# A change to a kernel

A Trainium2 kernel in Tile. Each change is traced through the code before it is run; then its result is given, and at the end why.

## The inputs

The reference program's inputs, by name, type and shape:

~~~text
x: float32 [3327, 256]
adj: float32 [3327, 3327]
L0_gnn_W1: float32 [64, 256]
L0_gnn_W2: float32 [64, 64]
L0_gnn_W3: float32 [64, 256]
L0_gnn_U1: float32 [2, 256, 256]
L0_gnn_U2: float32 [2, 256, 256]
L0_gnn_ln_g: float32 [256]
L0_gnn_ln_b: float32 [256]
L1_gnn_W_proj: float32 [256, 256]
L1_gnn_b_proj: float32 [256]
L1_gnn_W_gcn: float32 [256, 256]
L1_gnn_b_gcn: float32 [256]
L2_gnn_W: float32 [256, 256]
L2_gnn_a: float32 [512]
L3_gnn_W: float32 [256, 256]
L3_gnn_a: float32 [512, 1]
~~~

## The kernel

This version passes the check below. Parts that the changes do not touch are left out, as marked.

~~~python
import math
from contextlib import ExitStack
import concourse.bass as bass
import concourse.tile as tile
from concourse import bass_isa, mybir
from concourse.masks import make_identity
from concourse._compat import with_exitstack
F32 = mybir.dt.float32
BF16 = mybir.dt.bfloat16
I32 = mybir.dt.int32
U8 = mybir.dt.uint8
I8 = mybir.dt.int8
# ... lines 13 to 17 left out
P = 128
N = 3327
NT = 26
NP = NT * P
LAST = N - (NT - 1) * P
D = 256
DA = 64
XW = D + 2
HB = NT // 2
QB = [range(0, 7), range(7, 14), range(14, 20), range(20, 26)]
SUB = 1664
ROUNDS = 5
ON_ACT = [2, 1, 1, 2, 1]
JB = 4
FG = 3
# ... lines 33 to 43 left out
GROUP = 3
# ... lines 45 to 72 left out
):
# ... lines 74 to 77 left out
    dram = ctx.enter_context(tc.tile_pool(name="dram", bufs=1, space=DRAM))
# ... lines 79 to 102 left out
        st = small.tile([P, 6], F32, name="bn_st")
# ... lines 104 to 135 left out
        nc.vector.scalar_tensor_tensor(val, eq, t, val, ALU.mult, ALU.add, accum_out=accum)
    zz_d = dram.tile([NP, D], F32, name="zz_d")
    xf_d = dram.tile([NP, D], F32, name="xf_d")
    xf2_d = dram.tile([NP, D], F32, name="xf2_d")
    def layer0_general(l0):
        wp = l0.enter_context(tc.tile_pool(name="l0w", bufs=1))
# ... lines 142 to 145 left out
        tp = l0.enter_context(tc.tile_pool(name="l0t", bufs=2))
        sp = l0.enter_context(tc.tile_pool(name="l0s", bufs=2))
# ... lines 148 to 154 left out
        u1s = wp.tile([P, 2, 2, D], F32, name="u1s")
        u2s = wp.tile([P, 2, 2, D], F32, name="u2s")
# ... lines 157 to 160 left out
        kt = wp.tile([P, NP], F32, name="kt")
        def x_tile(name):
            return xp.tile([P, NT, XW], F32, tag="x", name=name)
        h = x_tile("h0")
# ... lines 165 to 169 left out
        for it in range(NT):
# ... lines 171 to 178 left out
        for it in range(NT):
# ... lines 180 to 182 left out
        def neighbours(s, it, xf):
            acc = ps_bufs["pool"].tile([P, XW], F32, tag="acc", name="acc")
            w = XW if s == 0 else D
            for hb in range(2):
                blk = ap_.tile([P, HB, P], F32, tag="blk", name="blk")
                nc.sync.dma_start(blk, adj_t[it, :, hb * HB : (hb + 1) * HB, :])
                if it // HB == hb:
                    nc.gpsimd.tensor_tensor(blk[:, it % HB, :], blk[:, it % HB, :], ident, ALU.add)
                for j in range(HB):
                    jc = hb * HB + j
                    nc.tensor.matmul(
                        acc[:, :w], blk[:, j, :], xf[:, jc, :w], start=(jc == 0), stop=(jc == NT - 1)
                    )
            if s == 0:
                nc.vector.reciprocal(rr[:, it : it + 1], acc[:, D : D + 1])
            row = tp.tile([P, D], F32, tag="xf_row", name="xf_row")
            nc.scalar.mul(row, acc[:, :D], rr[:, it : it + 1])
            if s == 0:
                nc.sync.dma_start(xf_d[it * P : (it + 1) * P, :], row)
            return row_t(row, tp, "xft", GROUP + 1)
        def probabilities(s, it, xa):
# ... lines 204 to 215 left out
            for c0, cw in CHUNKS:
                pl = ps_big()
# ... lines 218 to 229 left out
        def nucleus(ps_, on_act, between):
# ... lines 231 to 236 left out
            base = sp.tile([P, GROUP], F32, tag="base", name="base")
# ... lines 238 to 254 left out
            def take(c):
# ... lines 256 to 305 left out
        xa, xf = h, h
        groups = [list(range(i, min(i + GROUP, NT))) for i in range(0, NT, GROUP)]
        for s in range(2):
            xa_next = x_tile("xa1") if s == 0 else None
            if s == 1:
                xf = x_tile("xf1")
                nc.sync.dma_start(xf[:, :, :D], xf_d.rearrange("(t p) d -> p t d", p=P))
            for tiles in groups:
# ... lines 314 to 321 left out
                for i, it in enumerate(tiles):
# ... lines 323 to 325 left out
                        base = tp.tile([P, D], F32, tag="base", name="base_row")
                        nc.sync.dma_start(base, zz_d[it * P : (it + 1) * P, :])
                    norm = keep_nucleus(ps_[i], t[:, i : i + 1])
# ... lines 329 to 348 left out
            xa = xa_next
    def layers123_general(g):
        psum = g.enter_context(tc.tile_pool(name="psum_g", bufs=1, space=PSUM))
        ps_bufs.update(pool=psum, big=2, small=2)
        res = g.enter_context(tc.tile_pool(name="res", bufs=1))
# ... lines 354 to 358 left out
        wps = load_kxn(w_proj, "wps", res)
        wgs = load_kxn(w_gcn, "wgs", res)
        g_b = bcast_row(ln_g, D, "g_b", res)
        b_b = bcast_row(ln_b, D, "b_b", res)
        bp = res.tile([P, 2], F32, name="bp")
        nc.sync.dma_start(bp, b_proj.rearrange("(c p) -> p c", p=P))
        bg = bcast_row(b_gcn, D, "bg", res)
        def weights_of(w, a, name):
# ... lines 367 to 370 left out
            for c in range(2):
                for k in range(2):
                    junk = work.tile([P, D], F32, tag="junk_w", bufs=1, name="junk_w")
                    nc.vector.scalar_tensor_tensor(
                        junk, t[:, c, :D], 1.0, ab[:, k * D : (k + 1) * D], ALU.mult, ALU.mult,
                        accum_out=t[:, c, D + k : D + k + 1],
# ... lines 377 to 401 left out
        for span in spans:
# ... lines 403 to 410 left out
        for span in spans:
# ... lines 412 to 424 left out
            for k, it in enumerate(span):
                ht = normed_t(xs[:, it, :], mv1, rstd, k)
                ps = ps_small()
                for m in range(2):
                    for c in range(2):
                        nc.tensor.matmul(
                            ps[:, m * P : (m + 1) * P], wps[:, c, m * P : (m + 1) * P], ht[:, c, :],
# ... lines 432 to 434 left out
                for m in range(2):
                    nc.scalar.activation(h2[:, m, :], ps[:, m * P : (m + 1) * P], AF.Tanh, bias=bp[:, m : m + 1])
                ps = ps_small()
                for c in range(2):
                    nc.tensor.matmul(ps[:, :D], h2[:, c, :], wgs[:, c, :], start=(c == 0), stop=(c == 1))
                nc.scalar.copy(gw[:, it, :D], ps[:, :D])
# ... lines 441 to 445 left out
        def load_adj_rows(pool, it, **kw):
            t = pool.tile([P, NP], F32, tag="adj", name="adj_rows", **kw)
# ... lines 448 to 453 left out
        with tc.tile_pool(name="l1g", bufs=2) as lg, tc.tile_pool(name="l1g1", bufs=1) as lg1:
            for it in range(NT):
                ar = load_adj_rows(lg, it)
                fl = lg1.tile([P, NP], F32, tag="fl", name="fl")
# ... lines 458 to 467 left out
                junk = lg1.tile([P, NP], BF16, tag="junk", name="junk")
                nc.vector.memset(t, 2.0**-126)
                for r in range(30):
# ... lines 471 to 478 left out
                    nc.vector.tensor_scalar(junk, fl, cand, None, ALU.is_ge, ALU.add, accum_out=cnt)
                    nc.vector.scalar_tensor_tensor(cnt, cnt, float(TOP_K), cand, ALU.is_ge, ALU.mult)
                    nc.vector.tensor_tensor(t, t, cnt, ALU.max)
                def ties(val):
                    above = small.tile([P, 1], F32, name="above")
                    nc.vector.tensor_scalar(junk, val, t, None, ALU.is_gt, ALU.add, accum_out=above)
# ... lines 485 to 487 left out
                eq = lg1.tile([P, NP], BF16, tag="eq", name="eq")
                cs = lg1.tile([P, NP], F32, tag="cs", name="cs")
# ... lines 490 to 493 left out
        def attention(xin, w, eye, finish):
# ... lines 495 to 497 left out
            for span in spans:
                mv = stats_tile("mv_a")
                for k, it in enumerate(span):
                    stats_of(mv[:, k, :], xin[:, it, :])
                rstd = rstd_of(mv, "rstd_a", len(span))
                for k, it in enumerate(span):
# ... lines 504 to 509 left out
                    nc.scalar.copy(wh[:, it, :D], ps[:, :D])
                    nc.vector.tensor_copy(sd[:, it, :], ps[:, D : D + 2])
            with tc.tile_pool(name="att", bufs=2) as at, tc.tile_pool(name="att1", bufs=1) as at1:
                dk = at1.tile([P, NP], F32, name="dk")
                for quad in QUADS:
                    pb = ps_big()
                    for k, jc in enumerate(quad):
                        nc.tensor.transpose(
                            pb[:, k * P : (k + 1) * P], sd[:, jc, 1:2].to_broadcast([P, P]), ident
                        )
                    nc.scalar.copy(dk[:, quad[0] * P : (quad[-1] + 1) * P], pb[:, : len(quad) * P])
# ... lines 521 to 526 left out
                if not eye:
# ... lines 528 to 537 left out
                    nc.scalar.copy(whsum, ps[:, :D])
                def rows_ahead(span):
                    n = len(span)
                    top = at.tile([P, 4], F32, tag="top", name="top")
                    for k, it in enumerate(span):
                        pos = at.tile([P, NP], U8, tag="pos", name="pos_rows")
                        nc.sync.dma_start(pos, pos_d[it])
                        junk = at.tile([P, NP], BF16, tag="junk", bufs=1, name="junk")
                        nc.vector.tensor_tensor_reduce(
                            junk[:, :N], pos[:, :N], dk[:, :N], 1.0, 0.0, ALU.mult, ALU.max,
                            accum_out=top[:, k : k + 1],
                        )
                    nc.vector.tensor_scalar(top[:, :n], top[:, :n], low, None, ALU.add)
                    s, d = (sd[:, span[0] : span[-1] + 1, q] for q in range(2))
# ... lines 552 to 562 left out
                    for q in range(2):
# ... lines 564 to 568 left out
                        nc.scalar.copy(out_[:, q, : n * P], pb[:, : n * P])
                    return out_
                sb = rows_ahead(spans[0])
                for i, span in enumerate(spans):
                    n = len(span)
# ... lines 574 to 576 left out
                    for j0 in range(0, NT, JB):
                        nj = min(JB, NT - j0)
                        blk = at.tile([P, 4, JB, P], F32, tag="blk", bufs=3, name="blk_a")
                        nc.sync.dma_start(
                            blk[:, :n, :nj, :],
                            adj_t[span[0] : span[-1] + 1, :, j0 : j0 + nj, :].rearrange("t p j i -> p t j i"),
                        )
                        for j in range(nj):
                            jc = j0 + j
                            if eye and jc in span:
                                k = jc - span[0]
                                nc.vector.tensor_tensor(blk[:, k, j, :], blk[:, k, j, :], ident, ALU.max)
                            e1 = at.tile([P, 4 * P], F32, tag="e1", bufs=3, name="e1")
                            e2 = at.tile([P, 4 * P], F32, tag="e2", bufs=3, name="e2")
                            nc.scalar.activation(e1[:, :m], sb[:, 0, :m], AF.Exp, bias=sd[:, jc, 1:2])
                            nc.scalar.activation(e2[:, :m], sb[:, 1, :m], AF.Exp, bias=d2[:, jc : jc + 1])
                            nc.vector.tensor_tensor(e1[:, :m], e1[:, :m], e2[:, :m], ALU.max)
                            e1v = e1.rearrange("p (t i) -> p t i", t=4)[:, :n, :]
# ... lines 595 to 597 left out
                            for k in range(n):
                                nc.tensor.matmul(
                                    pos_[k], e1[:, k * P : (k + 1) * P], wh[:, jc, :],
                                    start=(jc == 0), stop=(jc == NT - 1),
                                )
                        if j0 == 2 * JB and i + 1 < len(spans):
                            sb_next = rows_ahead(spans[i + 1])
                    for k, it in enumerate(span):
# ... lines 606 to 636 left out
    pos_d = dram.tile([NT, P, NP], U8, name="pos_d")
    sign_d = dram.tile([NT, P, NT, P], I8, name="sign_d")
    spans = [list(range(i, min(i + 4, NT))) for i in range(0, NT, 4)]
    minus_half = const.tile([P, 1], F32, name="minus_half")
    nc.vector.memset(minus_half, -0.5)
    def layers(fast):
# ... lines 643 to 645 left out
        big = fast.enter_context(tc.tile_pool(name="big", bufs=1, reuse_waits="tile"))
        psf = fast.enter_context(tc.tile_pool(name="psum_f", bufs=1, space=PSUM))
        def ps_wide():
            return psf.tile([P, 2 * 512], F32, tag="wide", bufs=2, name="ps_wide")
        def ps_acc():
            return psf.tile([P, 512], F32, tag="acc", name="ps_acc0")
# ... lines 652 to 655 left out
        def slot(tag, shape, name, dtype=F32):
            return big.tile(shape, dtype, tag=tag, name=name)
        def nodes(tags, w, name):
            ts = [slot(tag, [P, HB, w], f"{name}_{n}") for n, tag in enumerate(tags)]
            return lambda it: ts[it // HB][:, it % HB, :]
# ... lines 661 to 675 left out
        def layer0(wp, mp, ap_, tp, sp):
            def turned(src, tag, bufs):
                t = tp.tile([P, 2, P], F32, tag=tag, bufs=bufs, name=tag)
                transposed(src, t.rearrange("p c r -> p (c r)"))
                return t
            q_d = dram.tile([2, NT, DA, P], F32, name="q_d")
            wkq = wp.tile([P, 2, 2, P], F32, name="wkq")
            for f in range(2):
                nc.sync.dma_start(
                    wkq[:, f, :, f * DA : (f + 1) * DA], w3t.rearrange("(c p) n -> p c n", p=P)
                )
            w12 = ap_.tile([P, 7 * P], F32, tag="blk", name="w12")
            nc.sync.dma_start(w12[:DA, :D], w1)
            nc.sync.dma_start(w12[:DA, D : D + DA], w2t)
            for c in range(2):
                ps = ps_row()
                nc.tensor.matmul(
                    ps[:, :DA], w12[:DA, c * P : (c + 1) * P], w12[:DA, D : D + DA], start=True, stop=True
                )
                for f in range(2):
                    nc.scalar.copy(wkq[:, f, c, (1 - f) * DA : (2 - f) * DA], ps[:, :DA])
# ... lines 697 to 699 left out
            shares = wp.tile([P, 4, FG], F32, name="shares")
            for n, share in enumerate((TOP_P - 3e-5, TOP_P - 3.1e-5, TOP_P, 1.0 - TOP_P)):
                nc.vector.memset(shares[:, n, :], share)
            rr = wp.tile([P, NT], F32, name="rr")
            kt = slot("kt", [P, 2, NP // 2], "keys")
            below = slot("bl", [P, NP], "below")
            junk = mp.tile([P, NP], I8, name="junk_a")
            def e_slot(k):
                return slot(f"e{k}", [P, NP], f"e{k}")
            def u_tiles(s):
                pair = []
                for u, name in ((u1t, "u1s"), (u2t, "u2s")):
                    t = wp.tile([P, 2, D], F32, tag=name, name=name)
                    nc.sync.dma_start(t, u[s].rearrange("(c p) n -> p c n", p=P))
                    pair.append(t)
                return pair
            def keys_of(xt, s, it):
                ps = ps_row()
                f, i = divmod(it, HB)
                for c in range(2):
# ... lines 720 to 734 stand in the diff
                    stats_of(mv[:, k, :], h(it)[:, :D])
                nc.vector.tensor_scalar(mv[:, :n, 1], mv[:, :n, 1], EPS, None, ALU.add)
                nc.scalar.activation(mv[:, :n, 1], mv[:, :n, 1], AF.Sqrt)
                nc.vector.reciprocal(mv[:, :n, 1], mv[:, :n, 1])
                for k, it in enumerate(span):
                    row = h(it)[:, :D]
# ... lines 741 to 749 stand in the diff
                    n = len(chunks)
                    blk = ap_.tile([P, 7, P], F32, tag="blk", name="blk")
                    nc.sync.dma_start(blk[:, :n, :], adj_t[it, :, chunks[0] : chunks[0] + n, :])
                    if s == 0:
                        sg = tp.tile([P, 7, P], I8, tag="sg", bufs=1, name="sg")
                        nc.scalar.activation(sg[:, :n, :], blk[:, :n, :], AF.Sign)
                        nc.sync.dma_start(sign_d[it, :, chunks[0] : chunks[0] + n, :], sg[:, :n, :])
                    if it in chunks:
                        j = it - chunks[0]
                        nc.gpsimd.tensor_tensor(blk[:, j, :], blk[:, j, :], ident, ALU.add)
                    for j, jc in enumerate(chunks):
                        nc.tensor.matmul(
                            acc[:, :w], blk[:, j, :], xf(jc)[:, :w], start=(jc == 0), stop=(jc == NT - 1)
                        )
                    yield
                yield
                if s == 0:
                    nc.vector.reciprocal(rr[:, it : it + 1], acc[:, D : D + 1])
# ... lines 768 to 775 stand in the diff
                    base = tp.tile([P, D], F32, tag="base", bufs=1, name="base_row")
                    nc.sync.dma_start(base, zz_d[it * P : (it + 1) * P, :])
                xf_in = tp.tile([P, D], F32, tag="xf_in", name="xf_in")
                nc.sync.dma_start(xf_in, (xf_d, xf2_d)[s][it * P : (it + 1) * P, :])
                po = ps_out0()[:, :D]
                def products(wt, j0, m):
                    for k in range(m):
                        jc = j0 + k
                        nc.tensor.matmul(
                            po, wt[:, k * P : (k + 1) * P], xa(jc)[:, :D], start=(jc == 0), stop=(jc == NT - 1)
                        )
                ready = None
                for j0 in range(0, NT, 8):
                    m = min(8, NT - j0)
                    pt = ps_wide()
                    for k in range(m):
                        jc = j0 + k
                        nc.tensor.transpose(pt[:, k * P : (k + 1) * P], e[:, jc * P : (jc + 1) * P], ident)
                    wt = tp.tile([P, 8 * P], F32, tag="wt", name="wt")
                    nc.scalar.copy(wt[:, : m * P], pt[:, : m * P])
                    if ready:
# ... lines 797 to 802 stand in the diff
                else:
                    row = tp.tile([P, D], F32, tag="xa_row", bufs=1, name="xa_row")
                nc.scalar.mul(row, po, norm)
                yield
# ... lines 807 to 812 stand in the diff
                        nc.tensor.matmul(
                            pz[:, :D], lhs[:, cc, :], u[:, cc, :],
                            start=(n == 0 and cc == 0), stop=(n == 1 and cc == 1),
# ... lines 816 to 858 stand in the diff
                                pl[:, f * 512 : f * 512 + cw], q[f * DA : (f + 1) * DA, :],
# ... lines 860 to 872 stand in the diff
                v = sm("v", 8)
                V = v[:, :, G]
                c, aim, want = v[:, 3, G], v[:, 4, G], v[:, 6, G]
                x2, l1 = sm("x2", 4), sm("l1", 4)
                nc.vector.tensor_tensor(V[:, 0::2], Z.unsqueeze(1).to_broadcast([P, 4, g]), shares[:, :, G], ALU.mult)
                nc.vector.reciprocal(rz, Z)
                nc.vector.tensor_scalar(lz, Z.bitcast(I32), 1.0 / LOG, -127 / LOG * ONE - math.log(N), ALU.mult, ALU.add)
# ... lines 880 to 888 left out
                for i in range(g):
                    nc.vector.scalar_tensor_tensor(
                        below[:, :SUB], es[i][:, :SUB], v[:, 3, i : i + 1], es[i][:, :SUB],
                        ALU.is_lt, ALU.mult, accum_out=bq[:, i : i + 1],
                    )
                    if i < PARTS - 2:
                        yield
                for i in range(g, PARTS - 2):
                    yield
                nc.vector.scalar_tensor_tensor(x2[:, 0, G], bq, N / SUB, rz, ALU.mult, ALU.mult)
                nc.vector.scalar_tensor_tensor(x2[:, 1, G], c, ALPHA, rz, ALU.mult, ALU.mult)
                nc.vector.tensor_scalar(x2[:, 1, G], x2[:, 1, G], 1.0 - TOP_P, None, ALU.add)
                nc.vector.tensor_scalar(x2[:, 0:2, G], x2[:, 0:2, G], 1e-3, 0.8, ALU.max, ALU.min)
                nc.vector.tensor_scalar(x2[:, 2:4, G], x2[:, 0:2, G], -1.0, 1.0, ALU.mult, ALU.add)
                nc.vector.tensor_copy(l1[:, :, G], x2[:, :, G].bitcast(I32))
# ... lines 904 to 909 left out
                yield
                st = sm("st", 4)
                m, d = sm("m", 2), sm("d", 2)
                minus, ga, sa = sm("minus"), sm("ga"), sm("sa")
                nc.gpsimd.memset(st[:, 1, G], 0.0)
                nc.gpsimd.memset(st[:, 3, G], 3.0)
                for r in range(ROUNDS):
                    on_act = list(range(g - ON_ACT[r], g)) if g > 1 else []
# ... lines 918 to 925 stand in the diff
                        for i, n in on_act2[part : part + 1]:
                            nc.scalar.activation(
                                junk, es[i], (AF.Relu, AF.Sign)[n], bias=minus[:, 0, i : i + 1],
                                accum_out=(ga, sa)[n][:, 0, i : i + 1],
                            )
                        for i in on_dve[part : part + 1]:
                            nc.vector.scalar_tensor_tensor(
                                below, es[i], v[:, 3, i : i + 1], es[i], ALU.is_ge, ALU.mult,
                                accum_out=v[:, 1, i : i + 1],
                            )
                        yield
                    if on_act:
                        nc.vector.scalar_tensor_tensor(sa[:, 0, A], sa[:, 0, A], float(NP), v[:, 3, A], ALU.add, ALU.mult)
# ... lines 939 to 952 left out
                    al = ALPHA if r < ROUNDS - 1 else ALPHA_LAST
# ... lines 954 to 959 left out
                w9, run9, kept8 = (sp.tile([P, FG, n], F32, tag=q, name=q) for q, n in (("w9", 9), ("run9", 9), ("kept8", 8)))
                norm = sm("norm")[:, 0, G]
                for i, it in enumerate(tiles):
                    e = es[i]
                    b = slice(i, i + 1)
                    nc.vector.scalar_tensor_tensor(
                        below, e, v[:, 3, b], e, ALU.is_lt, ALU.mult, accum_out=bel[:, b]
                    )
                    nc.vector.max(w9[:, i, 1:9], below)
                    yield
                    nc.vector.tensor_tensor(w9[:, i, 0:1], want[:, b], bel[:, b], ALU.subtract)
                    nc.vector.tensor_tensor_scan(run9[:, i], starts, w9[:, i], 0.0, ALU.mult, ALU.add)
                    nc.vector.scalar_tensor_tensor(
                        kept8[:, i], run9[:, i, 0:8], 0.0, w9[:, i, 1:9], ALU.is_lt, ALU.mult, accum_out=tot8[:, b]
                    )
                    nc.vector.scalar_tensor_tensor(kept8[:, i], kept8[:, i], 0.0, kept8[:, i], ALU.is_equal, ALU.max)
                    nc.vector.tensor_reduce(least[:, b], kept8[:, i], AX.X, ALU.min)
                    nc.vector.scalar_tensor_tensor(e, e, least[:, b], e, ALU.is_ge, ALU.mult, accum_out=kept[:, b])
                    nc.vector.reciprocal(norm[:, b], kept[:, b])
# ... lines 979 to 995 stand in the diff
                    running.sort(key=lambda r: not r[1])
# ... lines 997 to 1027 stand in the diff
                for t, w in ((wps, w_proj), (wgs, w_gcn)):
                    nc.sync.dma_start(t, w.rearrange("(c p) n -> p c n", p=P))
                for t, v in ((g_b, ln_g), (b_b, ln_b)):
                    nc.sync.dma_start(t, bass.AP(tensor=v.tensor, offset=v.offset, ap=[[0, P], [1, D]]))
                nc.sync.dma_start(bp, b_proj.rearrange("(c p) -> p c", p=P))
                xs_ = nodes(("e2", "e3"), D, "xs")
# ... lines 1034 to 1042 stand in the diff
                hz, ht, h2 = (temps[:, it % 4, n, :] for n in range(3))
                nc.sync.dma_start(hz, zz_d[it * P : (it + 1) * P, :])
                scaled_by(hz, hz, norm_of(hz, sp, "mv_z"))
                nc.gpsimd.tensor_tensor(hz, hz, g_b, ALU.mult)
                nc.gpsimd.tensor_tensor(xs_(it), xs_(it), b_b, ALU.add)
                yield
                nc.vector.tensor_tensor(xs_(it), xs_(it), hz, ALU.add)
                scaled_by(hz, xs_(it), norm_of(xs_(it), sp, "mv_1"))
                transposed(hz, ht, relu=True)
                yield
                ps = ps_row()
                for m in range(2):
                    for c in range(2):
                        nc.tensor.matmul(
                            ps[:, m * P : (m + 1) * P], wps[:, c, m * P : (m + 1) * P],
                            ht[:, c * P : (c + 1) * P], start=(c == 0), stop=(c == 1),
                        )
                for m in range(2):
                    nc.scalar.activation(
                        h2[:, m * P : (m + 1) * P], ps[:, m * P : (m + 1) * P], AF.Tanh, bias=bp[:, m : m + 1]
                    )
                yield
                ps = ps_row()
                for c in range(2):
                    nc.tensor.matmul(
                        ps[:, :D], h2[:, c * P : (c + 1) * P], wgs[:, c, :], start=(c == 0), stop=(c == 1)
# ... lines 1069 to 1087 stand in the diff
            ap_ = l0.enter_context(tc.tile_pool(name="f0adj", bufs=3, reuse_waits="tile"))
            tp = l0.enter_context(tc.tile_pool(name="f0t", bufs=2, reuse_waits="tile"))
            sp = l0.enter_context(tc.tile_pool(name="f0s", bufs=3, reuse_waits="tile"))
            xs, gw = layer0(wp, mp, ap_, tp, sp)
        late = fast.enter_context(tc.tile_pool(name="late", bufs=1, reuse_waits="tile"))
        def weights_of(w, a, name):
            t = late.tile([P, 2, D + 2], F32, name=name)
# ... lines 1095 to 1097 left out
            for c in range(2):
                for k in range(2):
                    junk = late.tile([P, D], F32, tag="fin_a", bufs=2, name="junk_w")
                    nc.vector.scalar_tensor_tensor(
                        junk, t[:, c, :D], 1.0, ab[:, k * D : (k + 1) * D], ALU.mult, ALU.mult,
                        accum_out=t[:, c, D + k : D + k + 1],
# ... lines 1104 to 1113 left out
        pos_first = slot("kt", [P, 4, NP], "pos_first", U8)
        class Entry:
            def __init__(self, name, w, wh, dk_tag, eye):
# ... lines 1117 to 1119 left out
                self.dk = slot(dk_tag, [P, NP], f"dk{name}")
                self.tops = late.tile([P, 4, len(spans)], F32, name=f"tops{name}")
# ... lines 1122 to 1136 left out
            def tile_in(self, it, src):
# ... lines 1138 to 1149 left out
                nc.scalar.copy(wh, ps[:, : D + 2])
# ... lines 1151 to 1158 left out
            def spread(self, i):
                quad = spans[i]
                cols = slice(quad[0] * P, (quad[-1] + 1) * P)
                pb = ps_spread()
                for k, jc in enumerate(quad):
                    nc.tensor.transpose(
                        pb[:, k * P : (k + 1) * P], self.d2[:, jc, 1:2].to_broadcast([P, P]), ident
                    )
                nc.scalar.copy(self.dk[:, cols], pb[:, : len(quad) * P])
                for k in range(len(spans[0])):
                    junk = late.tile([P, 512], BF16, tag="junk_f", bufs=2, name="junk_f")
                    nc.vector.tensor_tensor_reduce(
                        junk[:, : len(quad) * P], pos_first[:, k, cols], self.dk[:, cols],
                        1.0, 0.0, ALU.mult, ALU.max, accum_out=self.tops[:, k, i : i + 1],
# ... lines 1173 to 1178 left out
        ends = [span[-1] for span in spans]
        places = [slot(f"e{4 + n}", [P, 2, HB * P], f"blk1_{n}") for n in range(2)]
        entry2 = Entry("2", w2l, nodes(("a0", "a1"), D + 2, "wh2"), "bl", True)
        with tc.tile_pool(name="l1", bufs=2, reuse_waits="tile") as l1:
            po2 = None
            for it in range(NT):
# ... lines 1185 to 1187 left out
                for hb in range(2):
                    filt = places[hb][:, it % 2, :]
                    nc.sync.dma_start(
                        filt, adj_t[it, :, hb * HB : (hb + 1) * HB, :].rearrange("p j i -> p (j i)")
# ... lines 1192 to 1194 left out
                    for j in range(HB):
                        jc = hb * HB + j
                        nc.tensor.matmul(
                            po, filt[:, j * P : (j + 1) * P], gw(jc), start=(jc == 0), stop=(jc == NT - 1)
                        )
                ar = slot(f"e{it % 2}", [P, NP], "adj_rows")
# ... lines 1201 to 1205 left out
                pos = pos_first[:, it, :] if it in spans[0] else l1.tile([P, NP], U8, tag="pos", name="pos")
                nc.vector.tensor_scalar(
                    pos[:, :N], ar[:, :N], 0.0, None, ALU.is_gt, ALU.add, accum_out=counts[:, it : it + 1]
# ... lines 1209 to 1215 left out
                if it in ends:
                    entry2.spread(ends.index(it))
        att = fast.enter_context(tc.tile_pool(name="att", bufs=1, reuse_waits="tile"))
        e0, e4, e5 = (slot(f"e{k}", [P, NP], f"places{k}") for k in (0, 4, 5))
        exps = [e0[:, 1024 * k : 1024 * (k + 1)] for k in range(3)]
        exps2 = [t[:, :1024] for t in (e4, e5)]
        exps, exps2 = ([t.rearrange("p (t j i) -> p t j i", t=4, j=2) for t in ts] for ts in (exps, exps2))
        sbs = [e5[:, 1024 * k : 1024 * (k + 1)].rearrange("p (q m) -> p q m", q=2) for k in (1, 2)]
        junk = e4[:, 1024 : 1024 + NP // 2].bitcast(BF16)
        count = [0, 0]
        def attention(entry, finish, following=None):
            wh, sd, d2, eye = entry.wh, entry.sd, entry.d2, entry.eye
            todo = []
            def scores_of(span, top):
                n = len(span)
                nc.vector.tensor_scalar(top[:, :n], top[:, :n], entry.low, None, ALU.add)
                s, d = (sd[:, span[0] : span[-1] + 1, q] for q in range(2))
# ... lines 1233 to 1244 left out
                for q in range(2):
# ... lines 1246 to 1250 left out
                    nc.scalar.copy(out_[:, q, : n * P], pb[:, : n * P])
                return out_
            top = late.tile([P, 4], F32, tag="top", bufs=2, name="top")
            nc.vector.tensor_reduce(top, entry.tops, AX.X, ALU.max)
            sb = scores_of(spans[0], top)
            for i, span in enumerate(spans):
                n = len(span)
                m = n * P
                ahead = spans[i + 1] if i + 1 < len(spans) else []
# ... lines 1260 to 1263 left out
                if not eye:
                    pb = ps_spread()
                    for k, it in enumerate(span):
# ... lines 1267 to 1269 left out
                    alone = slot(f"a{i % 2}", [P, 4 * P], "alone")
                    nc.scalar.copy(alone[:, :m], pb[:, :m])
                for b, j0 in enumerate(range(0, NT, JB)):
                    nj = min(JB, NT - j0)
                    blk = att.tile([P, 4 * JB * P + NP], I8, tag="blk", bufs=4, name="blk_s")
                    signs = blk[:, : 4 * JB * P].rearrange("p (t j i) -> p t j i", t=4, j=JB)
                    nc.sync.dma_start(
                        signs[:, :n, :nj, :],
                        sign_d[span[0] : span[-1] + 1, :, j0 : j0 + nj, :].rearrange("t p j i -> p t j i"),
                    )
                    for j in range(0, nj, 2):
                        jc = j0 + j
                        for q in range(2):
                            if eye and jc + q in span:
                                own = signs[:, jc + q - span[0], j + q, :]
                                nc.vector.tensor_tensor(own, own, ident, ALU.max)
                        e1, e2 = exps[count[1] % 3][:, :n], exps2[count[1] % 2][:, :n]
                        count[1] += 1
                        for q in range(2):
                            nc.scalar.activation(e1[:, :, q, :], s0, AF.Exp, bias=sd[:, jc + q, 1:2])
                            nc.scalar.activation(e2[:, :, q, :], s1, AF.Exp, bias=d2[:, jc + q, 0:1])
                        nc.vector.tensor_tensor(e1, e1, e2, ALU.max)
                        nc.vector.scalar_tensor_tensor(
                            e1, signs[:, :n, j : j + 2, :], 0.0, e1, ALU.is_gt, ALU.min
                        )
                        for q in range(2):
                            for k in range(n):
                                nc.tensor.matmul(
                                    pos_[k], e1[:, k, q, :], wh(jc + q)[:, : D + 1],
                                    start=(jc + q == 0), stop=(eye and jc + q == NT - 1),
                                )
                    if 1 <= b <= len(ahead):
                        pos = blk[:, 4 * JB * P :].bitcast(U8)
                        nc.sync.dma_start(pos, pos_d[ahead[b - 1]])
                        nc.vector.tensor_tensor_reduce(
                            junk[:, :N], pos[:, :N], entry.dk[:, :N], 1.0, 0.0, ALU.mult, ALU.max,
                            accum_out=top[:, b - 1 : b],
# ... lines 1307 to 1309 left out
                    if b > 1 and todo:
                        todo.pop(0)()
                for k, it in enumerate(span):
                    if not eye:
                        nc.tensor.matmul(
                            pos_[k], alone[:, k * P : (k + 1) * P], entry.part, start=False, stop=True
# ... lines 1316 to 1320 left out
                if following is not None:
                    todo += [lambda it=it: following.tile_in(it, xn(it)) for it in span]
                    todo.append(lambda i=i: following.spread(i))
            for work in todo:
                work()
        entry3 = Entry("3", w3l, nodes(("h0", "h1"), D + 2, "wh3"), "e1", False)
# ... lines 1327 to 1354 left out
        nc.vector.tensor_scalar(valid, ident[:, LAST : LAST + 1], -1.0, 1.0, ALU.mult, ALU.add)
# ... lines 1356 to 1377 left out
):
    import numpy as np
    import concourse.bacc as bacc
    from concourse.bass_utils import run_bass_kernel_spmd
    adj = np.asarray(adj)
    padded = np.zeros((NP, NP), adj.dtype)
# ... lines 1384 to 1408 left out
    for name, a in arrays.items():
        a = np.ascontiguousarray(a)
        ins[f"in_{name}"] = a
        aps.append(nc.dram_tensor(f"in_{name}", a.shape, mybir.dt.from_np(a.dtype), kind="ExternalInput").ap())
    aps.append(nc.dram_tensor("out_x", (N, D), F32, kind="ExternalOutput").ap())
# ... lines 1414 to 1416 left out
~~~

## The check

Each version is built for the chip and then run in the instruction-level simulator with its race detector on. The run must end, and the outputs must be finite and agree with the reference within bounds. A version can fail by a data race, a semaphore race, a deadlock, NaN or inf, wrong values, a read of memory that it has not written, or a refusal by the build. The simulator fills memory that was never written with NaN and refuses most reads of bytes that still belong to an earlier tile. Tile gives a tile its slot at its first write; tiles of one tag take their slots in the order in which the code first writes them, while other ready work may be reordered; a deadlock over slots is found when the kernel is built. The race detector takes semaphore waits and drains, with what follows from them, as order. Queue order serves between TensorE's matmuls and transposes, except in the row-tile case below; on another engine it does not order a compute instruction's write after an earlier compute instruction's read, whatever the distance. It also counts as data races, when nothing orders them, two engines on one PSUM bank and 32-partition quadrant, reads included; two matmuls from different row tiles of one tiling mode into one bank and quadrant; and two Pool instructions in which different Q7 cores both read or both write the same 16 partitions, the cores being counted from each operand's start partition. A wait on an engine's compute instruction covers its earlier compute instructions. Most reads of SBUF or PSUM bytes last written under another tensor's name are refused, padding included.

## Change 1, to the kernel above

~~~diff
--- before.py
+++ after.py
@@ -720,15 +720,23 @@
                     nc.tensor.matmul(ps[:, :P], wkq[:, f, c, :], xt[:, c, :], start=(c == 0), stop=(c == 1))
                 b, o = f * DA, (1 - f) * DA
                 nc.scalar.copy(kt[b : b + DA, s, i * P : (i + 1) * P], ps[b : b + DA, :P])
+                if it == NT - 1:
+                    c = i * P + LAST
+                    nc.scalar.copy(kt[b : b + DA, s, c : c + P - LAST], kt[b : b + DA, s, 2 * c - i * P - P : c])
                 qs = tp.tile([P, P], F32, tag="qs", name="qs")
                 nc.scalar.copy(qs[o : o + DA, :], ps[o : o + DA, :P])
                 nc.sync.dma_start(q_d[s, it], qs[o : o + DA, :])
+            gone = {n: [set(), set()] for n in ("keyed", "asked", "read", "summed")}
+            gone["near"] = [0, 0]
+            gone["groups"] = [0, 0]
+            made = {"x2": None, "us": [None, None], "entry": None}
+            spans_h = [list(range(f * HB + k, min(f * HB + k + 4, f * HB + HB))) for f in range(2) for k in range(0, HB, 4)]
             h = nodes(("h0", "h1"), XW, "h")
             nc.gpsimd.memset(h(NT - 1), 0.0)
             for it in range(NT):
                 for a, b in rows_to_load(it):
                     nc.sync.dma_start(h(it)[a:b, :D], x[it * P + a : it * P + b])
-            for span in spans:
+            for span in [spans_h[k] for n in range(4) for k in (n, n + 4)]:
                 n = len(span)
                 mv = sp.tile([P, 4, 2], F32, tag="mv0", name="mv0")
                 for k, it in enumerate(span):
@@ -741,9 +749,12 @@
                     scaled_by(row, row, mv[:, k, :])
                     nc.scalar.activation(row, row, AF.Relu)
                     keys_of(turned(row, "xt", 2), 0, it)
+                    gone["keyed"][0].add(it)
             for it in range(NT):
                 nc.gpsimd.memset(h(it)[:, D:], 1.0)
             def neighbours(s, it, xf):
+                if s:
+                    yield from until(lambda: made["x2"])
                 acc = ps_acc()
                 w = XW if s == 0 else D
                 for chunks in QB:
@@ -768,8 +779,9 @@
                 row = tp.tile([P, D], F32, tag="xf_row", name="xf_row")
                 nc.scalar.mul(row, acc[:, :D], rr[:, it : it + 1])
                 nc.sync.dma_start((xf_d, xf2_d)[s][it * P : (it + 1) * P, :], row)
+                gone["near"][s] += 1
                 yield
-            def weighted(s, it, e, norm, xa, xa_next, us):
+            def weighted(s, it, e, norm, xa, xa_next):
                 if s == 0:
                     base = h(it)[:, :D]
                 else:
@@ -797,6 +809,7 @@
                         products(*ready)
                     ready = wt, j0, m
                     yield
+                gone["read"][s].add(it)
                 products(*ready)
                 if s == 0:
                     row = xa_next(it)[:, :D]
@@ -807,6 +820,8 @@
                 xt = turned(row, "xt", 2)
                 xft = turned(xf_in, "xft", 2)
                 yield
+                yield from until(lambda: made["us"][s])
+                us = made["us"][s]
                 pz = ps_row()
                 for n, (lhs, u) in enumerate(((xft, us[0]), (xt, us[1]))):
                     for cc in range(2):
@@ -816,43 +831,56 @@
                         )
                 if s == 0:
                     keys_of(xt, 1, it)
+                    gone["keyed"][1].add(it)
                 yield
                 zrow = tp.tile([P, D], F32, tag="zrow", bufs=1, name="zrow")
                 nc.vector.tensor_tensor(zrow, pz[:, :D], base, ALU.add)
                 nc.sync.dma_start(zz_d[it * P : (it + 1) * P, :], zrow)
+                gone["summed"][s].add(it)
                 yield
             PARTS = 4
-            def group(s, tiles, xa, xf, xa_next, us, slots, products_of, also):
+            def group(s, tiles, xa, xf, xa_next, slots, near, also):
                 g = len(tiles)
                 es = []
+                gone["groups"][0] += 1
+                order = gone["groups"][0]
+                yield from until(lambda: gone["groups"][1] >= order - 3)
                 def sm(name, n=1):
                     return sp.tile([P, n, FG], F32, tag=name, name=name)
                 T = slice(tiles[0], tiles[-1] + 1)
                 short, end, Z, bel, tot8, least, kept = (left[:, s, n, T] for n in range(7))
                 nm = sm("nm")
                 def evicted(e, pl, c0, cw, n, mx):
-                    parts = [(slice(0, 2), cw, n)] if cw == 512 else [(0, cw, n), (1, cw - 1, n + 1)]
-                    for f, w, k in parts:
-                        nc.vector.tensor_scalar(
-                            e.rearrange("p (f c) -> p f c", f=2)[:, f, c0 : c0 + w],
-                            pl.rearrange("p (f c) -> p f c", f=2)[:, f, :w],
-                            1.0, None, ALU.mult, ALU.max, accum_out=mx[:, k : k + 1],
-                        )
-                def scaled(i, e, mx):
+                    nc.vector.tensor_scalar(
+                        e.rearrange("p (f c) -> p f c", f=2)[:, :, c0 : c0 + cw],
+                        pl.rearrange("p (f c) -> p f c", f=2)[:, :, :cw],
+                        1.0, None, ALU.mult, ALU.max, accum_out=mx[:, n : n + 1],
+                    )
+                def scaled(i, mx):
+                    e = es[i]
                     nc.vector.tensor_reduce(nm[:, 0, i : i + 1], mx, AX.X, ALU.max, negate=True)
                     nc.scalar.activation(
                         e[:, :N], e[:, :N], AF.Exp, bias=nm[:, 0, i : i + 1], accum_out=Z[:, i : i + 1]
                     )
                     nc.gpsimd.memset(e[:, N:], 0.0)
-                last = None
+                last, mx = [], None
                 for i, it in enumerate(tiles):
-                    q = tp.tile([P, P], F32, tag="q", name="q")
-                    for f in range(2):
-                        nc.sync.dma_start(q[f * DA : (f + 1) * DA, :], q_d[s, it])
-                    e = slots(it)
-                    es.append(e)
-                    mx = sp.tile([P, 5], F32, tag="mx", name="mx")
                     for n, (c0, cw) in enumerate(HALF_CHUNKS):
+                        keys = {h * HB + k // P for h in range(2) for k in range(c0, c0 + cw, P)}
+                        if n == 0:
+                            keys = keys | {it}
+                        ready = lambda: keys <= gone["keyed"][s] and (n or slots(s, it, False))
+                        if not ready():
+                            if last:
+                                evicted(*last.pop())
+                            yield from until(ready)
+                        if n == 0:
+                            q = tp.tile([P, P], F32, tag="q", name="q")
+                            for f in range(2):
+                                nc.sync.dma_start(q[f * DA : (f + 1) * DA, :], q_d[s, it])
+                            e = slots(s, it, True)
+                            es.append(e)
+                            before, mx = mx, sp.tile([P, 4], F32, tag="mx", name="mx")
                         pl = ps_wide()
                         for f in range(2):
                             nc.tensor.matmul(
@@ -860,13 +888,14 @@
                                 kt[f * DA : (f + 1) * DA, s, c0 : c0 + cw], start=True, stop=True,
                             )
                         if last:
-                            evicted(*last)
+                            evicted(*last.pop())
                         if i and n == 0:
-                            scaled(i - 1, es[i - 1], last[-1])
-                        last = e, pl, c0, cw, n, mx
+                            scaled(i - 1, before)
+                        last.append((e, pl, c0, cw, n, mx))
                         yield True
-                evicted(*last)
-                scaled(g - 1, es[g - 1], last[-1])
+                    gone["asked"][s].add(it)
+                evicted(*last.pop())
+                scaled(g - 1, mx)
                 yield
                 G = slice(0, g)
                 lz, k, gr, u0, bq, rz, a = (sm(n)[:, 0, G] for n in ("lz", "k", "gr", "u0", "bq", "rz", "a"))
@@ -918,8 +947,7 @@
                     A = slice(on_act[0], g) if on_act else None
                     if on_act:
                         nc.scalar.mul(minus[:, 0, A], v[:, 3, A], -1.0)
-                    if r >= ROUNDS - len(products_of):
-                        also.append(neighbours(s, products_of[r - ROUNDS + len(products_of)], xf))
+                    also += [neighbours(s, it, xf) for it in near[r * len(near) // ROUNDS : (r + 1) * len(near) // ROUNDS]]
                     on_act2 = [(i, n) for i in on_act for n in range(2)]
                     on_dve = [i for i in range(g) if i not in on_act]
                     for part in range(PARTS):
@@ -979,17 +1007,22 @@
                     nc.gpsimd.tensor_copy(left[:, s, 0:2, it], run9[:, i, 0:9:8])
                     yield
                     yield
-                    also.append(weighted(s, it, e, norm[:, b], xa, xa_next, us))
+                    also.append(weighted(s, it, e, norm[:, b], xa, xa_next))
                     yield
-            def overlapped(makers, apart, later=(), when=None):
+                gone["groups"][1] += 1
+            def until(test):
+                while not test():
+                    yield
+            def overlapped(begun):
                 running, also, tick = [], [], 0
-                makers = list(makers)
-                waiting = dict(enumerate(later))
-                while makers or running or also or waiting:
-                    for k in [k for k in waiting if when(k) <= tick]:
-                        also.append(waiting.pop(k))
-                    if makers and tick % apart == 0:
-                        running.append((makers.pop(0)(also), True))
+                begun = sorted(begun, key=lambda b: b[0])
+                while begun or running or also:
+                    while begun and begun[0][0] <= tick:
+                        is_group, maker = begun.pop(0)[1:]
+                        if is_group:
+                            running.append((maker(also), True))
+                        else:
+                            also.append(maker())
                     for gen in list(also):
                         if next(gen, "end") == "end":
                             also.remove(gen)
@@ -997,31 +1030,66 @@
                     steps = [(gen, next(gen, "end")) for gen, _ in running]
                     running = [r for r in steps if r[1] != "end"]
                     tick += 1
-            groups = [list(range(i, min(i + FG, NT))) for i in range(0, NT, FG)]
+                    assert tick < 5000
+            def cut(first):
+                ends = [0, *first]
+                while NT - ends[-1] > FG:
+                    ends.append(ends[-1] + FG)
+                if NT - ends[-1] > 1:
+                    ends.append(NT - 1)
+                ends.append(NT)
+                return [list(range(a, b)) for a, b in zip(ends, ends[1:])]
+            groups = [cut([1]), cut([2])]
             xa1 = nodes(("a0", "a1"), D, "xa1")
-            us0 = u_tiles(0)
-            overlapped(
-                [
-                    lambda also, t=t: group(0, t, h, h, xa1, us0, lambda it: e_slot(it % 6), t, also)
-                    for t in groups
-                ],
-                7 * PARTS,
-            )
-            xf = []
-            for f in range(2):
-                t = slot(f"e{2 + f}", [P, HB, D], f"xf{f}")
-                nc.sync.dma_start(t, xf_d[f * HB * P : (f + 1) * HB * P, :].rearrange("(t p) d -> p t d", p=P))
-                xf.append(t)
-            us1 = u_tiles(1)
-            def slots(it):
+            made["us"][0] = u_tiles(0)
+            def slots(s, it, take):
                 k = it % 6
-                return slot(f"h{k - 2}", [P, NP], f"e_h{k}") if k in (2, 3) else e_slot(k)
-            def products_of(t):
-                return [] if t is groups[-1] else t + groups[-1] if t is groups[-2] else t
-            made = []
+                if s == 0:
+                    if not take:
+                        return it < 6 or it - 6 in gone["read"][0]
+                    return e_slot(k)
+                tag = ("e4", "e5", "h0", "h1", "e0", "e1")[k]
+                if not take:
+                    if it >= 6:
+                        return it - 6 in gone["read"][1]
+                    if k in (2, 3):
+                        return len(gone["summed"][0]) == NT and gone["near"][0] == NT
+                    return NT - 4 + (0, 1, None, None, 2, 3)[k] in gone["read"][0]
+                return slot(tag, [P, NP], f"e_{tag}")
+            def second_x():
+                yield from until(lambda: gone["near"][0] == NT and {20, 21} <= gone["read"][0])
+                xf = []
+                for f in range(2):
+                    t = slot(f"e{2 + f}", [P, HB, D], f"xf{f}")
+                    nc.sync.dma_start(
+                        t, xf_d[f * HB * P : (f + 1) * HB * P, :].rearrange("(t p) d -> p t d", p=P)
+                    )
+                    xf.append(t)
+                made["x2"] = xf
+                yield from until(lambda: len(gone["summed"][0]) == NT)
+                made["us"][1] = u_tiles(1)
+            begun, tick = [], 0
+            for s in range(2):
+                if s:
+                    begun.append((tick - 7 * PARTS, False, second_x))
+                for n, t in enumerate(groups[s]):
+                    near = t
+                    if n == len(groups[s]) - 3:
+                        near = list(range(t[0], NT))
+                    elif n > len(groups[s]) - 3:
+                        near = []
+                    if s == 0:
+                        make = lambda also, t=t, near=near: group(0, t, h, h, xa1, slots, near, also)
+                    else:
+                        make = lambda also, t=t, near=near: group(
+                            1, t, xa1, lambda jc: made["x2"][jc // HB][:, jc % HB, :], None, slots, near, also
+                        )
+                    begun.append((tick, True, make))
+                    end = tick
+                    tick += 7 * PARTS * len(t) // FG
             def places():
-                if made:
-                    return made
+                if made["entry"]:
+                    return made["entry"]
                 w_1 = [ap_.tile([P, 7 * P], F32, tag="blk", name=f"w_1{n}") for n in range(3)]
                 wps, wgs = (t[:, : 2 * D].rearrange("p (c n) -> p c n", c=2) for t in w_1[:2])
                 g_b, b_b, bp = w_1[2][:, :D], w_1[2][:, D : 2 * D], w_1[2][:, 2 * D : 2 * D + 2]
@@ -1034,9 +1102,13 @@
                 gw_ = nodes(("h0", "h1"), D, "gw")
                 temps = slot("kt", [P, 4, 3, D], "temps")
                 nc.gpsimd.memset(xs_(NT - 1), 0.0)
-                made.extend((wps, wgs, g_b, b_b, bp, xs_, gw_, temps))
-                return made
+                made["entry"] = wps, wgs, g_b, b_b, bp, xs_, gw_, temps
+                return made["entry"]
             def entered(it):
+                yield from until(
+                    lambda: it in gone["summed"][1] and len(gone["asked"][1]) == NT and gone["near"][1] == NT
+                    and {NT - 4, NT - 5} <= gone["read"][1]
+                )
                 wps, wgs, g_b, b_b, bp, xs_, gw_, temps = places()
                 for a, b in rows_to_load(it):
                     nc.sync.dma_start(xs_(it)[a:b], x[it * P + a : it * P + b])
@@ -1069,19 +1141,9 @@
                     )
                 nc.scalar.copy(gw_(it), ps[:, :D])
                 yield
-            overlapped(
-                [
-                    lambda also, t=t: group(
-                        1, t, xa1, lambda jc: xf[jc // HB][:, jc % HB, :], None, us1, slots,
-                        products_of(t), also,
-                    )
-                    for t in groups
-                ],
-                7 * PARTS,
-                [entered(it) for it in range(NT)],
-                lambda it: 7 * PARTS * (len(groups) - 1) + (3 * PARTS + it if it < NT - 2 else 14 * PARTS),
-            )
-            return made[5:7]
+            begun += [(end - 7 + it, False, lambda it=it: entered(it)) for it in range(NT)]
+            overlapped(begun)
+            return made["entry"][5:7]
         with ExitStack() as l0:
             wp = l0.enter_context(tc.tile_pool(name="f0w", bufs=1, reuse_waits="tile"))
             mp = l0.enter_context(tc.tile_pool(name="f0m", bufs=1, reuse_waits="tile"))
~~~

### Trace

Step 1. Hunks in order.
- `keys_of`: for `it == NT - 1`, a ScalarE copy of one column inside `kt`.
- New `gone` and `made` bookkeeping; `spans_h` replaces `spans` for the first norm pass.
- `gone["keyed"]` marks; `neighbours(1, …)` gated on `made["x2"]`; `gone["near"]` counts.
- `weighted`: `us` read late; `read` and `summed` marks.
- `group`: gates on slots and keys, `mx` of 4 columns, one `evicted` form, `last` a list.
- Rounds: `near[r * len(near) // ROUNDS : (r + 1) * len(near) // ROUNDS]` replaces one product per round.
- `overlapped`, `cut`, `slots`, `second_x`: both layer-0 steps go in one schedule; tags e0 to e5, h0, h1.
- `entered` gated; returns `made["entry"][5:7]`.

Step 2. Pad column of `kt`. LAST = 3327 - 25*128 = 127. For it = 25, f = 1 and i = 12, so b = 64 and c = 1536 + 127 = 1663. The destination is 1663:1664 and the source is 2*1663 - 1536 - 128 = 1662 up to 1663. Both are one column on partitions 64 to 127, inside 1664. The source is written by the copy just above. SBUF to SBUF on ScalarE is legal.

Step 3. Do four `mx` columns suffice? Each half is 1664 = 3*512 + 128 columns, so n runs 0 to 3. `evicted` writes column n only. The pad score duplicates that of column 3326, so the maximum is unharmed, and `nc.gpsimd.memset(e[:, N:], 0.0)` clears it afterwards. The indices agree.

Step 4. `spans_h`: per half k = 0, 4, 8, 12, eight spans, the last of each half holding one tile. Order 0, 4, 1, 5, 2, 6, 3, 7 covers all 26. `mv` is [P, 4, 2] and n is at most 4.

Step 5. Is a slot retaken before its old reads are traced? In step s = 0, e_slot(it % 6) needs it - 6 in `read[0]`, and that mark follows the last `nc.tensor.transpose` of e. At the change of step, the last s = 0 holders are 24→e0, 25→e1, 20→e2, 21→e3, 22→e4, 23→e5. `slots(1, …)` asks for 22, 23, 24, 25 for e4, e5, e0, e1, which matches. h0 and h1 wait for all of `summed[0]` and `near[0] == NT`, which covers `base` and `xf`. `second_x` waits on 20 and 21 for e2 and e3.

`entered` asks for {22, 21} although h0 was last held by tile 20. Tile 20's `weighted` is appended ahead of 21's in the same group and has no gate before its mark, so 21 implies 20. That closes as well.

Step 6. Does `weighted(s, it)` read `xf_d` before it is traced as written? For group [0], near has one item, appended at r = 4 on tick T. `neighbours` takes chunks at T+1 to T+4, an empty step at T+5, and the DMA at T+6. The printed yields put `weighted` no earlier than T+8. For s = 1, a group passes its last chunks only when all keys are marked, which follows `read[0]` of tile 25, so `made["x2"]` is set by about then.

Step 7. Now the rounds. `cut([1])` gives ends 0, 1, 4, 7, 10, 13, 16, 19, 22, 25, 26: ten groups. For n = 7, the group is [19, 20, 21] and `near = list(range(t[0], NT))` is 19 to 25, seven tiles. The slices r*7//5 are: r = 0 takes 0:1, r = 1 takes 1:2, r = 2 takes 2:4, r = 3 takes 4:5, r = 4 takes 5:7. Round 2 therefore appends `neighbours` for tiles 21 and 22 on one tick. The removed form appended one tile per round. Question: can two of these run in lockstep?

Step 8. `for gen in list(also)` advances each generator once a tick. With A = tile 21 and B = tile 22, both start on the tick after the append, and the earlier tile's four chunks (appended one round, four ticks, before) are already traced. Each `neighbours` takes one `QB` part per tick. The traced order of tag "blk" is thus A0, B0, A1, B1, A2, B2, A3, B3.

Resources: the blk pool is `name="f0adj", bufs=3`. The accumulator is `psf.tile([P, 512], F32, tag="acc", name="ps_acc0")` in a pool with `bufs=1`, so it has one slot. A's first matmul takes acc. B's first matmul needs that slot, and it is released only after `nc.scalar.mul(row, acc[:, :D], …)` of A, which needs A's stop matmul with chunk A3.

Step 9. Slots by hand.
- A0, B0, A1 fill the three. A0's matmuls run and free it. B0's matmuls cannot start, since acc belongs to A.
- B1 takes A0's slot and stays. A1 runs and frees its slot.
- A2 takes that slot, runs and frees it. B2 takes it.
- Now B0, B1, B2 hold all three slots. A3 is next in the tag's order and needs one.

A3 waits for a B chunk; B's matmuls wait for acc; acc waits for A3. No other ready work breaks this: B2's first write is a DMA that precedes A3 in tag order, and first writes of one tag keep code order. Reordering matmuls does not help, for B has no second acc slot.

Step 10. Check against single-tile rounds. A tile appended at T has its chunks at T+1 to T+4, and the next, appended at T+4, starts at T+5. Chunks never interleave, so the old one-per-round schedule was free of this cycle. With three near tiles, r*3//5 gives at most one per round. Only the lists of seven (s = 0) and six (s = 1; r = 4 takes 4:6) double up. Consecutive groups start 28 ticks apart with 20 ticks of rounds, so no other overlap is needed for the fault.

Step 11. Remaining places. A group held up by keys calls `evicted(*last.pop())` before `until`, so no "wide" bank is held through that wait. `us[1]` is loaded after all `summed[0]`, so the one-slot u1s and u2s tags have their readers traced. `temps` on "kt" waits for all 26 `asked[1]`. Nothing there fails sooner. What `reuse_waits="tile"` does in detail is not printed; it adds no slots in the pool calls shown.

Step 12. Forecast. The cycle among blk (three slots) and acc (one slot) at tiles 21 and 22 of step 0 holds on every schedule that respects tag order, and it would be found while the kernel is built, before any value is computed. A deadlock is expected first.

Verdict before the run: it deadlocks (chance of passing: 5 in 100).

### Result

The version deadlocked.

~~~text
DeadlockException: Deadlock detected!
Tile u1s_6628 (needed by I-6629, InstDMACopy from kernel.py::713) is waiting for a slot of tag 'u1s' (without tag= or offset=, a tile's tag is its name) of pool 'f0w' (bufs=1); all of that tag's slots are held by u1s_661.
Tile u2s_6630 (needed by I-6631, InstDMACopy from kernel.py::713) is waiting for a slot of tag 'u2s' (without tag= or offset=, a tile's tag is its name) of pool 'f0w' (bufs=1); all of that tag's slots are held by u2s_663.
Tile base_row_7260 (needed by I-7261, InstDMACopy from kernel.py::789) is waiting for a slot of tag 'base' of pool 'f0t' (bufs=1); all of that tag's slots are held by base_row_7124.
Tile ps_acc0_5216 (needed by I-5222, InstMatmult from kernel.py::772) is waiting for a slot of tag 'acc' of pool 'psum_f' (bufs=1); all of that tag's slots are held by ps_acc0_5203.
Tile blk_5296 (needed by I-5297, InstDMACopy from kernel.py::763) is waiting for a slot of tag 'blk' (without tag= or offset=, a tile's tag is its name) of pool 'f0adj' (bufs=3); all of that tag's slots are held by blk_5217, blk_5259, blk_5285.
Tile xs_0_11655 (needed by I-11661, InstDMACopy from kernel.py::1114) is waiting for a slot of tag 'e2' of pool 'big' (bufs=1); all of that tag's slots are held by xf0_5971.
Tile q_6620 (needed by I-6621, InstDMACopy from kernel.py::880) is waiting for a slot of tag 'q' (without tag= or offset=, a tile's tag is its name) of pool 'f0t' (bufs=2); all of that tag's slots are held by q_6233, q_6608.
Tile st_7963 (needed by I-7969, InstMemset from kernel.py::943) is waiting for a slot of tag 'st' (without tag= or offset=, a tile's tag is its name) of pool 'f0s' (bufs=3); all of that tag's slots are held by st_6729, st_6820, st_7709.
Tile ps_wide_6613 (needed by I-6614, InstMatmult from kernel.py::886) is waiting for a slot of tag 'wide' of pool 'psum_f' (bufs=2); all of that tag's slots are held by ps_wide_6480, ps_wide_6602.
[cut]
~~~

## Trying a fix

Step 9 found it: `ps_acc0_5216` waits on `ps_acc0_5203`, and `blk_5296` on three held chunks; the message is cut. Neighbour rows must be traced singly, before `weighted` reads them. The same unlimited start lets tiles four apart overwrite `temps[:, it % 4]` in `entered`; its start needs gating too.

~~~diff
--- before.py
+++ after.py
@@ -727,5 +727,5 @@
                 nc.scalar.copy(qs[o : o + DA, :], ps[o : o + DA, :P])
                 nc.sync.dma_start(q_d[s, it], qs[o : o + DA, :])
-            gone = {n: [set(), set()] for n in ("keyed", "asked", "read", "summed")}
+            gone = {n: [set(), set()] for n in ("keyed", "asked", "read", "summed", "entered")}
             gone["near"] = [0, 0]
             gone["groups"] = [0, 0]
@@ -756,4 +756,5 @@
                 if s:
                     yield from until(lambda: made["x2"])
+                yield from until(lambda: gone["near"][s] == it)
                 acc = ps_acc()
                 w = XW if s == 0 else D
@@ -783,4 +784,5 @@
                 yield
             def weighted(s, it, e, norm, xa, xa_next):
+                yield from until(lambda: gone["near"][s] > it)
                 if s == 0:
                     base = h(it)[:, :D]
@@ -1109,4 +1111,5 @@
                     lambda: it in gone["summed"][1] and len(gone["asked"][1]) == NT and gone["near"][1] == NT
                     and {NT - 4, NT - 5} <= gone["read"][1]
+                    and (it < 4 or it - 4 in gone["entered"][1])
                 )
                 wps, wgs, g_b, b_b, bp, xs_, gw_, temps = places()
@@ -1141,4 +1144,5 @@
                     )
                 nc.scalar.copy(gw_(it), ps[:, :D])
+                gone["entered"][1].add(it)
                 yield
             begun += [(end - 7 + it, False, lambda it=it: entered(it)) for it in range(NT)]
~~~

The `near` lists run from 0 to 25 in order, so the count admits each tile only after its predecessor's `acc` reader is traced, and chunks cannot interleave. The wait in `weighted` covers rows that now come later. In `entered`, a quarter of `temps` is reused only after its last read. No tile is added. The remaining risk is another slot cycle that the first one hid, at the join of the two steps, where groups wait on each other. Chance of passing: 77 in 100.

The patched version passed the check.

The pass confirms that the deadlock is gone, on the check alone, for the patched version was not run on a chip. The patch cures it. "Neighbour rows must be traced singly" is too strong: with three `blk` slots and one `acc` slot it is enough that fewer than three chunks of later rows come before a row's last chunk, and the patch keeps the rows further apart than that. The waits in `weighted` and `entered` were not tested alone; no run showed the `temps` overwrite.

## Why change 1 failed

The deciding rule, that first writes of one tag keep code order, comes from the stated check; it lets a later row's chunks sit in front of the chunk that would free the accumulator. Before the change, `if r >= ROUNDS - len(products_of)` appended at most one tile per round, and a round of four parts gave its four `QB` chunks time to be written.

On a chip. The build stops while the instructions are being ordered, so no program exists and nothing reaches a chip.

The trace in hindsight. Steps 7 to 9 decided it.

Step 10 is false in "Consecutive groups start 28 ticks apart". `tick += 7 * PARTS * len(t) // FG` gives 28 only after a group of three; it gives 18 after two and 9 after one, and gates can delay a group further. The conclusion does not need the figure.

Step 3's chunk widths rest on `HALF_CHUNKS`, which is left out. Step 6's "by about then" for `made["x2"]` is an estimate that the runs do not settle.

Step 5 checked `entered` for slots only. Its starts are one tick apart, `end - 7 + it`, but the gate needs all of `asked[1]`, which is complete only after the last group's four chunks. Several tiles then start on one tick, and those four apart share a part of `temps`. That is a recount from the code; the deadlock stopped the build before any value could show it.

To carry over. When jobs in a schedule of generators can overlap in their ticks, whether or not they start on the same one, write out the interleaved first writes of every shared tag. Check whether one job can hold all the input slots while waiting for an accumulator slot that the other frees only after its last input. Check buffers indexed by hand in the same way, for no slot guards them.
